# A change to a kernel

A Trainium2 kernel in Tile for eight cores. Each change is traced through the code before it is run; then its result is given, and at the end why.

## The inputs

From the reference program:

~~~python
kernel_name = 'mk_decoder_preln_d1_seqx_r8_87e9a8'
~~~

The reference program's inputs, by name, type and shape, before any split over the cores:

~~~text
x: bfloat16 [8, 128, 512]
ctx_4096: bfloat16 [8, 128, 512]
L0_attn_Wqkv: bfloat16 [512, 544]
L0_attn_Wo: bfloat16 [512, 512]
L0_ffn_A_w: bfloat16 [512, 512]
L0_ffn_B_w: bfloat16 [512, 512]
L0_ffn_Wq_w: bfloat16 [16, 512]
L0_ffn_keys: bfloat16 [64, 16]
~~~

## The kernel

This version passes the check below.

~~~python
import numpy as np
import ml_dtypes
import concourse.bass as bass
from concourse import mybir
from concourse.libnrt import PhysicalAddress
from concourse.replica_groups import get_dma_mask_from_physical, logical_to_physical_core_id
AF = mybir.ActivationFunctionType
ALU = mybir.AluOpType
AX = mybir.AxisListType
bf = mybir.dt.bfloat16
f32 = mybir.dt.float32
CORES = ("core_a", "core_b", "hbm")
NEG = -1e30
def input_shard_spec():
    return {"x": (CORES, None, None), "ctx_4096": (CORES, None, None)}
def _constants():
    n = 128
    t = np.arange(n)
    f = np.arange(64)
    ang = 2 * np.pi * np.outer(t, f) / n
    c, s = np.cos(ang), np.sin(ang)
    nyq = np.cos(np.pi * t)
    s_n = s.copy()
    s_n[:, 0] = nyq
    c_0 = c.copy()
    c_0[:, 0] = 0
    f1 = np.concatenate([c, s_n], 1)
    f2 = np.concatenate([s, c_0], 1)
    w = np.full((64, 1), 2.0)
    w[0] = 1
    g1 = np.concatenate([w * c.T / n, 2 * c.T / n], 0)
    g1[64] = nyq / n
    g2 = np.concatenate([-2 * s.T / n, 2 * s.T / n], 0)
    g2[64] = 0
    phi = 2 * np.pi * np.outer(t, t + 0.5) / 256
    dc, ds = np.cos(phi), np.sin(phi)
    ident = np.eye(n)
    tri = np.where(np.arange(64)[None, :] <= (t % 64)[:, None], 0.0, NEG)
    kaug = np.zeros((n, n))
    for h in range(4):
        v = t * 2.0 ** (-(h + 1) / 4)
        hi = v.astype(ml_dtypes.bfloat16).astype(np.float64)
        kaug[32 * h + 16] = hi
        kaug[32 * h + 17] = v - hi
    blk = np.zeros((n, 4))
    for h in range(4):
        blk[32 * h:32 * h + 16, h] = 0.25
        blk[32 * h + 16:32 * h + 18, h] = 1
    qaug = np.zeros((n, 8))
    for h in range(4):
        qaug[32 * h + 16:32 * h + 18] = 2.0 ** -np.arange(8)
    dup = np.zeros((n, n))
    dup[t % 64, t] = 1
    ones = np.full((n, n), 1.0 / 512)
    parts = dict(ident=ident, tri=tri, kaug=kaug, blk=blk, qaug=qaug, dup=dup,
                 ones=ones, f1=f1, f2=f2, dc=dc, ds=ds, dps=dc + ds, dms=dc - ds, g1=g1, g2=g2,
                 e1=(dc + ds).T / n, e2=-ds.T / n, e3=-dc.T / n)
    off, o = {}, 0
    for k, v in parts.items():
        off[k] = (o, v.shape[1])
        o += v.shape[1]
    return np.concatenate(list(parts.values()), 1).astype(ml_dtypes.bfloat16), off
def kernel(tc, ins, outs):
    nc = tc.nc
    blob, off = _constants()
    cdram = nc.inline_tensor(blob, name="cblob")
    split = off["ones"][0]
    ET = mybir.EngineType
    with tc.sbuf_pool(name="sb", bufs=1) as sb, tc.psum_pool(name="ps", bufs=1) as ps:
        bufs_of = dict(s=3, t=2, pv=1, r0=1, r1=1)
        def psum(tag, shape=(128, 512), dtype=f32):
            return ps.tile(list(shape), dtype, name=tag, tag=tag, bufs=bufs_of[tag])
        def mm(o, a, b, start=False, stop=False, more=False):
            nc.tensor.matmul(o, lhsT=a, rhs=b, start=start, stop=stop, skip_group_check=more)
        nc.scalar.preload_act_table_set("natural_log_exp_and_others")
        x = sb.tile([128, 512], bf, name="x")
        cb = sb.tile(list(blob.shape), bf, name="cb")
        w = sb.tile([128, 4, 544], bf, name="w")
        ctx = sb.tile([128, 512], bf, name="ctx")
        vlast = sb.tile([128, 512], bf, name="vlast")
        wo = sb.tile([128, 4, 512], bf, name="wo")
        at = sb.tile([128, 4, 512], bf, name="at")
        bt = sb.tile([128, 4, 512], bf, name="bt")
        wqr = sb.tile([16, 512], bf, name="wqr")
        keys = sb.tile([64, 16], bf, name="keys")
        wp = sb.tile([128, 4, 1152], bf, name="wp")
        wp32 = wp[:].rearrange("p a b -> p (a b)").bitcast(f32)
        v1 = sb.tile([128, 17], bf, name="v1")
        vlo = sb.tile([128, 2, 17], bf, name="vlo")
        every_all = sb.tile([128, 7, 512], bf, name="every")
        every = [every_all[:, i, :] for i in range(7)]
        u_ = sb.tile([128, 512], bf, name="u_")
        def const(name):
            o, n = off[name]
            return cb[:, o:o + n]
        ident = const("ident")
        wp_q = wp[:, :, 0:1024].rearrange("p k (h r) -> p k h r", r=32)
        wp_k = wp[:, :, 1024:1152].rearrange("p k (h r) -> p k h r", r=32)
        w_q = w[:, :, 0:512].rearrange("p k (h r) -> p k h r", r=16)
        nc.sync.dma_start(out=x[:], in_=ins["x"][0])
        nc.scalar.dma_start(out=cb[:, 0:split], in_=cdram[:, 0:split])
        nc.sync.dma_start(out=w[:], in_=ins["L0_attn_Wqkv"].rearrange("(k p) n -> p k n", p=128))
        nc.sync.dma_start(out=ctx[:], in_=ins["ctx_4096"][0])
        nc.sync.dma_start(out=cb[:, split:], in_=cdram[:, split:])
        nc.sync.dma_start(out=wo[:], in_=ins["L0_attn_Wo"].rearrange("(k p) n -> p k n", p=128))
        nc.sync.dma_start_transpose(out=at[:], in_=ins["L0_ffn_A_w"][:, :])
        nc.sync.dma_start_transpose(out=bt[:], in_=ins["L0_ffn_B_w"][:, :])
        atc = sb.tile([128, 4, 512], bf, name="atc")
        am = sb.tile([128, 512], f32, name="am")
        wqc = sb.tile([16, 512], bf, name="wqc")
        wm = sb.tile([16, 1], f32, name="wm")
        wj = sb.tile([16, 512], bf, name="wj")
        with tc.manual_schedule(engines={ET.PE, ET.Activation, ET.DVE, ET.Pool}):
            nc.gpsimd.memset(wp32[:, 1152:2304], 0.0)
            nc.gpsimd.memset(vlo[:], 0.0)
            nc.gpsimd.dma_start(out=vlast[:], in_=ins["ctx_4096"][0, 127:128, :].to_broadcast([128, 512]))
            nc.gpsimd.dma_start(out=wqr[:], in_=ins["L0_ffn_Wq_w"][:, :])
            nc.gpsimd.dma_start(out=keys[:], in_=ins["L0_ffn_keys"][:, :])
            nc.gpsimd.memset(every_all[:].rearrange("p a b -> p (a b)").bitcast(f32), 0.0)
            nc.gpsimd.tensor_copy(wp_q[:, 3, :, 0:16], w_q[:, 3])
            nc.gpsimd.tensor_tensor(u_[:], ctx[:], vlast[:], op=ALU.subtract)
            eps = sb.tile([128, 1], f32, name="eps")
            nc.vector.memset(eps[:], 1e-5)
            warm = sb.tile([128, 512], bf, name="warm")
            nc.vector.memset(warm[:], 0.0)
            nc.vector.memset(wp32[:, 0:1152], 0.0)
            nc.vector.memset(v1[:, 16:17], 1.0)
            def fill(p, n, cols=512):
                for i in range(n):
                    mm(p[:, 0:cols], warm[:, 0:128], warm[:, 0:cols], True, True)
            fill(psum("pv"), 8)
            def rstd_of(mv):
                nc.scalar.activation(mv[:, 3:4], mv[:, 1:2], AF.Ln, bias=eps[:])
                nc.scalar.activation(mv[:, 2:3], mv[:, 3:4], AF.Exp, scale=-0.5)
            st1 = sb.tile([128, 6], f32, name="st1")
            mv1 = sb.tile([128, 4], f32, name="mv1")
            xn = sb.tile([128, 512], bf, name="xn")
            nc.vector.bn_stats(st1[:], x[:])
            nc.vector.bn_aggr(mv1[:, 0:2], st1[:])
            rstd_of(mv1)
            nc.vector.tensor_scalar(xn[:], x[:], mv1[:, 0:1], mv1[:, 2:3], op0=ALU.subtract, op1=ALU.mult)
            xnt = sb.tile([128, 4, 128], bf, name="xnt")
            xp = psum("t", dtype=bf)
            for k in range(4):
                nc.tensor.transpose(xp[:, 128 * k:128 * k + 128], xn[:, 128 * k:128 * k + 128], ident)
            qps = [psum("s", (128, 2, 128)) for _ in range(3)] + [psum("pv", (128, 2, 128))]
            qaug = const("qaug").rearrange("p (g c) -> p g c", g=2)
            kp = psum("t", (128, 128))
            mm(kp[:], ident, const("kaug"), True)
            for c in range(4):
                mm(qps[c][:], ident, qaug[:, :, c:c + 1].to_broadcast([128, 2, 128]), True)
            for kt in range(4):
                nc.vector.tensor_copy(wp_k[:, kt, :, 0:16], w[:, kt, 512:528].unsqueeze(1).to_broadcast([128, 4, 16]))
            nc.scalar.copy(wp_q[:, 0, :, 0:16], w_q[:, 0])
            nc.vector.tensor_copy(xnt[:].rearrange("p a b -> p (a b)"), xp[:])
            nc.vector.tensor_copy(wp_q[:, 1, :, 0:16], w_q[:, 1])
            nc.vector.tensor_copy(wp_q[:, 2, :, 0:16], w_q[:, 2])
            blk = const("blk")
            for kt in range(4):
                mm(kp[:], wp[:, kt, 1024:1152], xnt[:, kt, :], False, kt == 3)
            kblk = sb.tile([128, 4, 128], bf, name="kblk")
            nc.vector.tensor_tensor(kblk[:], kp[:].unsqueeze(1).to_broadcast([128, 4, 128]),
                                    blk.unsqueeze(2).to_broadcast([128, 4, 128]), op=ALU.mult)
            qt = sb.tile([128, 2, 4, 2, 64], bf, name="qt")
            def q_pair(c, eng):
                for kt in range(4):
                    for g in range(2):
                        cc = c + 4 * g
                        mm(qps[c][:, g, :], wp[:, kt, 128 * cc:128 * cc + 128], xnt[:, kt, :], False, kt == 3 and g == 1)
                (nc.vector.tensor_copy if eng == "v" else nc.scalar.copy)(
                    qt[:, :, c, :, :], qps[c][:].rearrange("p g (l q) -> p l g q", l=2))
            def v_proj():
                vp = psum("r1")
                for kt in range(4):
                    mm(vp[:, 0:16], xnt[:, kt, :], w[:, kt, 528:544], kt == 0, kt == 3)
                nc.scalar.copy(v1[:, 0:16], vp[:, 0:16])
            def v_low():
                vd = psum("r0")
                mm(vd[:, 0:17], const("dup"), v1[:], True, True)
                nc.scalar.copy(vlo[0:64, 0, :], vd[0:64, 0:17])
                nc.scalar.copy(vlo[64:128, 1, :], vd[64:128, 0:17])
            tri = const("tri")
            units = [("hi", 0), ("hi", 1), ("lo", 0), ("hi", 2), ("hi", 3), ("lo", 1)]
            ss, nms, prs, pvs, pts = {}, {}, {}, {}, {}
            def scores(iu):
                kind, i = units[iu]
                s = ss[iu] = psum("s")
                if kind == "hi":
                    s3 = s[:].rearrange("p (h k) -> p h k", h=4)
                    mm(s3, qt[:, 1, i].rearrange("p g q -> p (g q)"), kblk[:], True)
                    mm(s3[:, :, 64:128], ident, tri.unsqueeze(1).to_broadcast([128, 4, 64]), False, True)
                    n = 4
                else:
                    s4 = s[:].rearrange("p (j h k) -> p j h k", j=2, h=4)
                    for j in range(2):
                        mm(s4[:, j], qt[:, 0, 2 * i + j].rearrange("p g q -> p (g q)"), kblk[:, :, 0:64], j == 0)
                    mm(s[:].rearrange("p (a k) -> p a k", k=64), ident, tri.unsqueeze(1).to_broadcast([128, 8, 64]), False, True)
                    n = 8
                nm = sb.tile([128, 8], bf, name="nm", bufs=3)
                nc.vector.reduce_max(nm[:, 0:n], s[:].rearrange("p (a k) -> p a k", a=n), axis=AX.X, negate=True)
                nms[iu] = (nm, n)
            def shift_exp(iu):
                s = ss[iu]
                nm, n = nms[iu]
                mm(s[:].rearrange("p (a k) -> p a k", a=n), ident,
                   nm[:, 0:n].unsqueeze(2).to_broadcast([128, n, 512 // n]), False, True, True)
                pr = prs[iu] = sb.tile([128, 512], bf, name="pr", bufs=3)
                nc.scalar.activation(pr[:], s[:], AF.Exp)
            def flip(iu, eng):
                tp = psum("t", dtype=bf)
                pt = pts[iu] = sb.tile([128, 4, 128], bf, name="pt", bufs=3)
                pf = pt[:].rearrange("p a b -> p (a b)")
                if eng == "s":
                    tq = psum("t", dtype=bf)
                for k in range(4):
                    nc.tensor.transpose((tq if eng == "s" and k > 1 else tp)[:, 128 * k:128 * k + 128],
                                        prs[iu][:, 128 * k:128 * k + 128], ident)
                if eng == "s":
                    nc.vector.tensor_copy(pf[:, 0:256], tp[:, 0:256])
                    nc.scalar.copy(pf[:, 256:512], tq[:, 256:512])
                else:
                    (nc.vector.tensor_copy if eng == "v" else nc.scalar.copy)(pf, tp[:])
            def values(iu):
                kind, i = units[iu]
                pt = pts[iu]
                if kind == "hi":
                    p, j = divmod(i, 2)
                    if p not in pvs:
                        pvs[p] = psum("pv", (128, 2, 8, 17))
                    for h in range(4):
                        mm(pvs[p][:, 1, 4 * j + h, :], pt[:, h, :], v1[:], True, True)
                else:
                    if i == 1:
                        pvs["lo"] = psum("s", (128, 2, 8, 17))
                    for b in range(4):
                        mm(pvs["lo" if i else 0][:, 0, 2 * b:2 * b + 2, :], pt[:, b, :], vlo[:], True, True)
            att = sb.tile([128, 2, 2, 2, 64], bf, name="att")
            an = sb.tile([128, 2, 2, 8, 16], bf, name="an")
            rec = sb.tile([128, 2, 2, 8, 1], f32, name="rec")
            def normalize(p, ls):
                n = 8 * (ls.stop - ls.start)
                pv = pvs["lo" if p == 1 and ls.start == 0 else p][:, ls].rearrange("p l h d -> p (l h) d")
                rc = rec[:, p, ls].rearrange("p l h d -> p (l h) d")
                nc.vector.reciprocal(rc, pv[:, :, 16:17])
                nc.vector.tensor_tensor(an[:, p, ls].rearrange("p l h d -> p (l h) d"), pv[:, :, 0:16],
                                        rc.to_broadcast([128, n, 16]), op=ALU.mult)
            def regroup(p, ls, eng):
                tp = psum("s", (128, 2, 128), bf)
                for l in range(ls.start, ls.stop):
                    nc.tensor.transpose(tp[:, l, :], an[:, p, l].rearrange("p a b -> p (a b)"), ident)
                (nc.vector.tensor_copy if eng == "v" else nc.scalar.copy)(att[:, p, :, ls], tp[:, ls].rearrange("p l (g q) -> p g l q", g=2))
            def project(p):
                for hf in range(2):
                    for g in range(2):
                        mm(r[hf][:], att[:, p, g].rearrange("p l q -> p (l q)"),
                           wo[:, p + 2 * g, 256 * hf:256 * hf + 256], False, p == 1 and g == 1)
            k12 = [sb.tile([128, 2, 256], (f32, bf)[i], name=f"k12{i}") for i in range(2)]
            us = sb.tile([128, 3, 512], bf, name="us")
            spec_ps = {}
            def spectrum(i, tag):
                m, src = (("f1", ctx), ("f2", ctx), ("dps", u_), ("dc", u_), ("ds", u_))[i]
                p = psum(tag) if isinstance(tag, str) else tag
                mm(p[:], const(m), src[:], True, True)
                spec_ps[i] = p
            def spectrum_copy(i):
                p = spec_ps[i]
                if i < 2:
                    for hf in range(2):
                        nc.scalar.copy(k12[hf][:, i, :], p[:, 256 * hf:256 * hf + 256])
                else:
                    nc.scalar.copy(us[:, i - 2, :], p[:])
            keyst = sb.tile([16, 64], bf, name="keyst")
            router = sb.tile([128, 4, 64], bf, name="router")
            both, lo, hi = slice(0, 2), slice(0, 1), slice(1, 2)
            q_pair(0, "a")
            nc.scalar.activation(wj[:], wqr[:], AF.Copy, scale=-1.0 / 512, accum_out=wm[:])
            nc.gpsimd.tensor_scalar(wqc[:], wqr[:], wm[:], None, op0=ALU.add)
            q_pair(1, "v")
            scores(0)
            q_pair(2, "a")
            scores(1)
            q_pair(3, "a")
            shift_exp(0)
            scores(2)
            v_proj()
            shift_exp(1)
            v_low()
            kpt = psum("r1", (16, 64), bf)
            nc.tensor.transpose(kpt[:], keys[:], ident[0:64, 0:64])
            nc.scalar.copy(keyst[:], kpt[:])
            flip(0, "v")
            scores(3)
            shift_exp(2)
            flip(1, "a")
            values(0)
            scores(4)
            shift_exp(3)
            flip(2, "v")
            values(1)
            scores(5)
            shift_exp(4)
            flip(3, "a")
            values(2)
            normalize(0, both)
            shift_exp(5)
            flip(4, "v")
            values(3)
            r = [psum("r0", (128, 256)), psum("r1", (128, 256))]
            for hf in range(2):
                mm(r[hf][:], ident, x[:, 256 * hf:256 * hf + 256], True)
            flip(5, "s")
            values(4)
            regroup(0, both, "a")
            normalize(1, hi)
            values(5)
            regroup(1, hi, "a")
            normalize(1, lo)
            project(0)
            regroup(1, lo, "v")
            spectrum(0, "t")
            spectrum_copy(0)
            project(1)
            spectrum(1, "t")
            spectrum_copy(1)
            rp = psum("s", (128, 4, 64))
            for k in range(4):
                mm(rp[:, k, :], wqc[:, 128 * k:128 * k + 128], keyst[:], True, True)
            spectrum(2, "t")
            amp = psum("pv")
            for k in range(4):
                mm(amp[:], const("ones"), at[:, k, :], k == 0, k == 3)
            x1c = sb.tile([128, 512], bf, name="x1c")
            st2 = sb.tile([128, 2, 6], f32, name="st2")
            mv2 = sb.tile([128, 4], f32, name="mv2")
            nmean = sb.tile([128, 1], f32, name="nmean")
            f1s = sb.tile([128, 128], bf, name="f1s")
            for hf in range(2):
                nc.vector.bn_stats(st2[:, hf, :], r[hf][:])
            nc.vector.bn_aggr(mv2[:, 0:2], st2[:].rearrange("p a b -> p (a b)"))
            rstd_of(mv2)
            nc.vector.tensor_scalar(nmean[:], mv2[:, 0:1], -1.0, None, op0=ALU.mult)
            nc.vector.tensor_scalar(x1c[:, 0:256], r[0][:], mv2[:, 0:1], None, op0=ALU.subtract)
            nc.vector.tensor_scalar(f1s[:], const("f1"), mv2[:, 2:3], None, op0=ALU.mult)
            nc.scalar.activation(x1c[:, 256:512], r[1][:], AF.Identity, bias=nmean[:])
            qfs = [psum("s", (128, 256)) for _ in range(2)]
            fill(qfs[1], 3, 256)
            for hf in range(2):
                mm(qfs[hf][:], f1s[:], x1c[:, 256 * hf:256 * hf + 256], True, True)
            for hf in range(2):
                mm(r[hf][:], ident, vlast[:, 256 * hf:256 * hf + 256], more=True)
            ctags = ("t", "t", "s", "s")
            m8 = sb.tile([128, 4, 8], f32, name="m8")
            nmx = sb.tile([128, 4], f32, name="nmx")
            rep = sb.tile([128, 4, 128], f32, name="rep")
            v9 = sb.tile([128, 4], f32, name="v9")
            ex = sb.tile([128, 4, 128], f32, name="ex")
            wt = sb.tile([128, 4, 128], bf, name="wt")
            wn = sb.tile([128, 4, 128], bf, name="wn")
            sm = sb.tile([128, 4], f32, name="sm")
            rs = sb.tile([128, 4], f32, name="rs")
            p12 = sb.tile([128, 2, 2, 256], bf, name="p12")
            corrs = {}
            qfb = sb.tile([128, 256], bf, name="qfb")
            def corr_mm(hf):
                src = qfs[hf]
                if hf:
                    nc.scalar.copy(qfb[:], src[:])
                    src = qfb
                nc.vector.tensor_tensor(p12[:, hf], src[:].unsqueeze(1).to_broadcast([128, 2, 256]), k12[hf][:], op=ALU.mult)
                for k in (2 * hf, 2 * hf + 1):
                    corrs[k] = psum(ctags[k], (128, 128))
                    c1 = slice(128 * (k % 2), 128 * (k % 2) + 128)
                    mm(corrs[k][:], p12[:, hf, 0, c1], const("g1"), True)
                    mm(corrs[k][:], p12[:, hf, 1, c1], const("g2"), False, True)
            def top8(hf):
                for k in (2 * hf, 2 * hf + 1):
                    nc.vector.max(m8[:, k, :], corrs[k][:])
            def drop8(hf, only=None):
                for k in (2 * hf, 2 * hf + 1) if only is None else (only,):
                    nc.vector.match_replace(rep[:, k, :], m8[:, k, :], corrs[k][:], -3.0e38)
            def exps(hf):
                for k in (2 * hf, 2 * hf + 1):
                    nc.vector.tensor_scalar(nmx[:, k:k + 1], m8[:, k, 0:1], -1.0, None, op0=ALU.mult)
                    nc.scalar.activation(ex[:, k, :], corrs[k][:], AF.Exp, bias=nmx[:, k:k + 1])
            def ninth(hf):
                hs = slice(2 * hf, 2 * hf + 2)
                nc.vector.reduce_max(v9[:, hs], rep[:, hs, :], axis=AX.X)
            def weights(hf):
                for k in (2 * hf, 2 * hf + 1):
                    nc.vector.scalar_tensor_tensor(wt[:, k, :], corrs[k][:], v9[:, k:k + 1], ex[:, k, :],
                                                   op0=ALU.is_ge, op1=ALU.mult, accum_out=sm[:, k:k + 1])
            def scale_w(hf):
                hs = slice(2 * hf, 2 * hf + 2)
                nc.vector.reciprocal(rs[:, hs], sm[:, hs])
                for k in (2 * hf, 2 * hf + 1):
                    nc.vector.tensor_scalar(wn[:, k, :], wt[:, k, :], rs[:, k:k + 1], None, op0=ALU.mult)
            tas, tbs = {}, {}
            def lags(hf):
                wtt = sb.tile([128, 256], bf, name="wtt", bufs=2)
                ta = psum("s", (128, 2, 256))
                tb = psum("s" if hf else "t", (128, 256))
                for k in range(2):
                    cs = slice(128 * k, 128 * k + 128)
                    wtp = psum("t", (128, 128), bf)
                    nc.tensor.transpose(wtp[:], wn[:, 2 * hf + k, :], ident)
                    nc.scalar.copy(wtt[:, cs], wtp[:])
                for k in range(2):
                    cs = slice(128 * k, 128 * k + 128)
                    mm(ta[:, 0, cs], const("dc"), wtt[:, cs], True, True)
                    mm(ta[:, 1, cs], const("dps"), wtt[:, cs], True, True)
                    mm(tb[:, cs], const("dms"), wtt[:, cs], True, True)
                tbc = sb.tile([128, 256], bf, name="tbc", bufs=2)
                nc.scalar.copy(tbc[:], tb[:])
                tas[hf], tbs[hf] = ta, tbc
            ka = sb.tile([128, 2, 2, 256], bf, name="ka")
            kb = sb.tile([128, 2, 256], bf, name="kb")
            def products(hf):
                cs = slice(256 * hf, 256 * hf + 256)
                nc.vector.tensor_tensor(ka[:, hf], tas[hf][:], us[:, 0:2, cs], op=ALU.mult)
                nc.vector.tensor_tensor(kb[:, hf], tbs[hf][:], us[:, 2, cs], op=ALU.mult)
                mm(r[hf][:], const("e1"), ka[:, hf, 0, :], more=True)
                mm(r[hf][:], const("e2"), ka[:, hf, 1, :], more=True)
                mm(r[hf][:], const("e3"), kb[:, hf], False, True, True)
            corr_mm(0)
            corr_mm(1)
            nc.scalar.copy(router[:], rp[:])
            spectrum_copy(2)
            nc.scalar.copy(am[:], amp[:])
            for k in range(4):
                nc.gpsimd.tensor_tensor(atc[:, k, :], at[:, k, :], am[:], op=ALU.subtract)
            sp3 = psum("s")
            fill(sp3, 3)
            spectrum(3, sp3)
            sp4 = psum("pv")
            fill(sp4, 3)
            spectrum(4, sp4)
            top8(0)
            exps(0)
            top8(1)
            drop8(0)
            exps(1)
            ninth(0)
            spectrum_copy(3)
            weights(0)
            drop8(1, 2)
            scale_w(0)
            drop8(1, 3)
            lags(0)
            ninth(1)
            spectrum_copy(4)
            weights(1)
            scale_w(1)
            lags(1)
            products(0)
            x2b = sb.tile([128, 512], bf, name="x2b")
            st3 = sb.tile([128, 2, 6], f32, name="st3")
            mv3 = sb.tile([128, 4], f32, name="mv3")
            x2t = sb.tile([128, 4, 128], bf, name="x2t")
            def x2_half(hf):
                nc.scalar.copy(x2b[:, 256 * hf:256 * hf + 256], r[hf][:])
                tp = psum("t", (128, 2, 128), bf)
                for k in range(2):
                    o = 256 * hf + 128 * k
                    nc.tensor.transpose(tp[:, k, :], x2b[:, o:o + 128], ident)
                return tp
            tp0 = x2_half(0)
            products(1)
            nc.vector.bn_stats(st3[:, 0, :], r[0][:])
            nc.scalar.copy(x2t[:, 0:2, :], tp0[:])
            tp1 = x2_half(1)
            nc.vector.bn_stats(st3[:, 1, :], r[1][:])
            nc.vector.bn_aggr(mv3[:, 0:2], st3[:].rearrange("p a b -> p (a b)"))
            nc.scalar.copy(x2t[:, 2:4, :], tp1[:])
            rstd_of(mv3)
            sp = psum("pv", (128, 64))
            zp = psum("s")
            for k in range(4):
                mm(sp[:], x2t[:, k, :], router[:, k, :], k == 0, k == 3)
            for k in range(4):
                mm(zp[:], x2t[:, k, :], atc[:, k, :], k == 0, k == 3)
            fill(psum("t"), 4)
            e8 = sb.tile([128, 16], f32, name="e8")
            er = sb.tile([128, 64], f32, name="er")
            nex = sb.tile([128, 1], f32, name="nex")
            ee = sb.tile([128, 64], f32, name="ee")
            ga = sb.tile([128, 64, 1], f32, name="ga")
            gs = sb.tile([128, 64, 1], f32, name="gs")
            es = sb.tile([128, 4], f32, name="es")
            gaf = ga[:].rearrange("p a b -> p (a b)")
            nc.vector.max(e8[:, 0:8], sp[:])
            nc.vector.tensor_scalar(nex[:], e8[:, 0:1], mv3[:, 2:3], -1.0, op0=ALU.mult, op1=ALU.mult)
            nc.vector.match_replace(er[:], e8[:, 0:8], sp[:], -3.0e38)
            nc.scalar.activation(ee[:], sp[:], AF.Exp, bias=nex[:], scale=mv3[:, 2:3])
            nc.vector.max(e8[:, 8:16], er[:])
            nc.vector.tensor_scalar(es[:, 2:3], mv3[:, 2:3], 2.0, None, op0=ALU.mult)
            nc.vector.scalar_tensor_tensor(gaf, sp[:], e8[:, 15:16], ee[:],
                                           op0=ALU.is_ge, op1=ALU.mult, accum_out=es[:, 0:1])
            nc.vector.reciprocal(es[:, 1:2], es[:, 0:1])
            nc.vector.tensor_scalar(gs[:].rearrange("p a b -> p (a b)"), gaf, es[:, 2:3], None, op0=ALU.mult)
            zg = sb.tile([128, 4, 16, 8], bf, name="zg")
            zt = sb.tile([128, 4, 128], bf, name="zt")
            tps = []
            def expert_out(k):
                for hf in range(2):
                    mm(r[hf][:], zt[:, k, :], bt[:, k, 256 * hf:256 * hf + 256], False, k == 3, True)
            for k in range(4):
                nc.vector.scalar_tensor_tensor(zg[:, k], zp[:, 128 * k:128 * k + 128].rearrange("p (e r) -> p e r", r=8),
                                               es[:, 1:2], gs[:, 16 * k:16 * k + 16, :].to_broadcast([128, 16, 8]),
                                               op0=ALU.mult, op1=ALU.mult)
                tp = psum("t" if k < 2 else "s", (128, 128), bf)
                nc.tensor.transpose(tp[:], zg[:, k].rearrange("p e r -> p (e r)"), ident)
                nc.scalar.copy(zt[:, k, :], tp[:])
                if k >= 2:
                    expert_out(k - 2)
            expert_out(2)
            expert_out(3)
            res = sb.tile([128, 512], bf, name="res")
            nc.vector.tensor_copy(res[:, 0:256], r[0][:])
            nc.scalar.copy(res[:, 256:512], r[1][:])
        nc.scalar.dma_start(out=outs[0][0], in_=res[:])
        with tc.collective(replica_groups=[list(range(8))], shared_outs=[e for e in every], sems=7) as cc:
            for arm in tc.SwitchCoreId([mybir.EngineType.Pool], n=256):
                rank = arm.logical % 8
                root = logical_to_physical_core_id(arm.logical - rank, arm.node_id_4, trn_type="TRN2")
                pa = PhysicalAddress.from_phys(root, node_id=arm.node_id_4)
                mask = get_dma_mask_from_physical(arm.pa.phys, root)
                if rank:
                    cc.remote_dma(every[rank - 1], res[:], remote_sem=cc.sems[rank - 1], pid=pa.pnc,
                                  routing_id=pa.rid, dma_engine_mask=mask)
                else:
                    cc.wait_entry_barrier(synchronizes=[e for e in every])
                    for r_ in range(1, 8):
                        peer = logical_to_physical_core_id(arm.logical + r_, arm.node_id_4, trn_type="TRN2")
                        cc.wait_inc(cc.sems[r_ - 1], bin(get_dma_mask_from_physical(peer, root)).count("1"),
                                    acquire=[every[r_ - 1]])
        for r_ in range(1, 8):
            (nc.sync if r_ % 2 else nc.scalar).dma_start(out=outs[0][r_], in_=every[r_ - 1])
~~~

## The check

Each version is built for the chip and then run in the instruction-level simulator with its race detector on. The run must end, and the outputs must be finite and agree with the reference within bounds. A version can fail by a data race, a semaphore race, a deadlock, NaN or inf, wrong values, a read of memory that it has not written, or a refusal by the build. The simulator fills memory that was never written with NaN and refuses most reads of bytes that still belong to an earlier tile. Tile gives a tile its slot at its first write; tiles of one tag take their slots in the order in which the code first writes them, while other ready work may be reordered; a deadlock over slots is found when the kernel is built.

## Change 1, to the kernel above

~~~diff
--- before.py
+++ after.py
@@ -82,7 +82,7 @@
         at = sb.tile([128, 4, 512], bf, name="at")
         bt = sb.tile([128, 4, 512], bf, name="bt")
         wqr = sb.tile([16, 512], bf, name="wqr")
-        keys = sb.tile([64, 16], bf, name="keys")
+        keyst = sb.tile([16, 64], bf, name="keyst")
         wp = sb.tile([128, 4, 1152], bf, name="wp")
         wp32 = wp[:].rearrange("p a b -> p (a b)").bitcast(f32)
         v1 = sb.tile([128, 17], bf, name="v1")
@@ -103,6 +103,7 @@
         nc.sync.dma_start(out=ctx[:], in_=ins["ctx_4096"][0])
         nc.sync.dma_start(out=cb[:, split:], in_=cdram[:, split:])
         nc.sync.dma_start(out=wo[:], in_=ins["L0_attn_Wo"].rearrange("(k p) n -> p k n", p=128))
+        nc.sync.dma_start(out=keyst[:], in_=ins["L0_ffn_keys"].rearrange("e r -> r e"))
         nc.sync.dma_start_transpose(out=at[:], in_=ins["L0_ffn_A_w"][:, :])
         nc.sync.dma_start_transpose(out=bt[:], in_=ins["L0_ffn_B_w"][:, :])
         atc = sb.tile([128, 4, 512], bf, name="atc")
@@ -115,7 +116,6 @@
             nc.gpsimd.memset(vlo[:], 0.0)
             nc.gpsimd.dma_start(out=vlast[:], in_=ins["ctx_4096"][0, 127:128, :].to_broadcast([128, 512]))
             nc.gpsimd.dma_start(out=wqr[:], in_=ins["L0_ffn_Wq_w"][:, :])
-            nc.gpsimd.dma_start(out=keys[:], in_=ins["L0_ffn_keys"][:, :])
             nc.gpsimd.memset(every_all[:].rearrange("p a b -> p (a b)").bitcast(f32), 0.0)
             nc.gpsimd.tensor_copy(wp_q[:, 3, :, 0:16], w_q[:, 3])
             nc.gpsimd.tensor_tensor(u_[:], ctx[:], vlast[:], op=ALU.subtract)
@@ -269,7 +269,6 @@
                         nc.scalar.copy(k12[hf][:, i, :], p[:, 256 * hf:256 * hf + 256])
                 else:
                     nc.scalar.copy(us[:, i - 2, :], p[:])
-            keyst = sb.tile([16, 64], bf, name="keyst")
             router = sb.tile([128, 4, 64], bf, name="router")
             both, lo, hi = slice(0, 2), slice(0, 1), slice(1, 2)
             q_pair(0, "a")
@@ -285,9 +284,6 @@
             v_proj()
             shift_exp(1)
             v_low()
-            kpt = psum("r1", (16, 64), bf)
-            nc.tensor.transpose(kpt[:], keys[:], ident[0:64, 0:64])
-            nc.scalar.copy(keyst[:], kpt[:])
             flip(0, "v")
             scores(3)
             shift_exp(2)
@@ -342,15 +338,19 @@
             nc.vector.tensor_scalar(x1c[:, 0:256], r[0][:], mv2[:, 0:1], None, op0=ALU.subtract)
             nc.vector.tensor_scalar(f1s[:], const("f1"), mv2[:, 2:3], None, op0=ALU.mult)
             nc.scalar.activation(x1c[:, 256:512], r[1][:], AF.Identity, bias=nmean[:])
+            nc.scalar.copy(router[:], rp[:])
+            nc.vector.tensor_copy(us[:, 0, :], spec_ps[2][:])
+            nc.scalar.copy(am[:], amp[:])
+            for k in range(4):
+                nc.gpsimd.tensor_tensor(atc[:, k, :], at[:, k, :], am[:], op=ALU.subtract)
             qfs = [psum("s", (128, 256)) for _ in range(2)]
-            fill(qfs[1], 3, 256)
             for hf in range(2):
                 mm(qfs[hf][:], f1s[:], x1c[:, 256 * hf:256 * hf + 256], True, True)
             for hf in range(2):
                 mm(r[hf][:], ident, vlast[:, 256 * hf:256 * hf + 256], more=True)
-            ctags = ("t", "t", "s", "s")
+            xt = psum("pv", (128, 4, 128))
             m8 = sb.tile([128, 4, 8], f32, name="m8")
-            nmx = sb.tile([128, 4], f32, name="nmx")
+            nmx = sb.tile([128, 4, 1], f32, name="nmx")
             rep = sb.tile([128, 4, 128], f32, name="rep")
             v9 = sb.tile([128, 4], f32, name="v9")
             ex = sb.tile([128, 4, 128], f32, name="ex")
@@ -359,161 +359,180 @@
             sm = sb.tile([128, 4], f32, name="sm")
             rs = sb.tile([128, 4], f32, name="rs")
             p12 = sb.tile([128, 2, 2, 256], bf, name="p12")
-            corrs = {}
             qfb = sb.tile([128, 256], bf, name="qfb")
-            def corr_mm(hf):
-                src = qfs[hf]
-                if hf:
-                    nc.scalar.copy(qfb[:], src[:])
-                    src = qfb
-                nc.vector.tensor_tensor(p12[:, hf], src[:].unsqueeze(1).to_broadcast([128, 2, 256]), k12[hf][:], op=ALU.mult)
-                for k in (2 * hf, 2 * hf + 1):
-                    corrs[k] = psum(ctags[k], (128, 128))
-                    c1 = slice(128 * (k % 2), 128 * (k % 2) + 128)
-                    mm(corrs[k][:], p12[:, hf, 0, c1], const("g1"), True)
-                    mm(corrs[k][:], p12[:, hf, 1, c1], const("g2"), False, True)
-            def top8(hf):
-                for k in (2 * hf, 2 * hf + 1):
-                    nc.vector.max(m8[:, k, :], corrs[k][:])
-            def drop8(hf, only=None):
-                for k in (2 * hf, 2 * hf + 1) if only is None else (only,):
-                    nc.vector.match_replace(rep[:, k, :], m8[:, k, :], corrs[k][:], -3.0e38)
-            def exps(hf):
-                for k in (2 * hf, 2 * hf + 1):
-                    nc.vector.tensor_scalar(nmx[:, k:k + 1], m8[:, k, 0:1], -1.0, None, op0=ALU.mult)
-                    nc.scalar.activation(ex[:, k, :], corrs[k][:], AF.Exp, bias=nmx[:, k:k + 1])
-            def ninth(hf):
-                hs = slice(2 * hf, 2 * hf + 2)
-                nc.vector.reduce_max(v9[:, hs], rep[:, hs, :], axis=AX.X)
-            def weights(hf):
-                for k in (2 * hf, 2 * hf + 1):
-                    nc.vector.scalar_tensor_tensor(wt[:, k, :], corrs[k][:], v9[:, k:k + 1], ex[:, k, :],
-                                                   op0=ALU.is_ge, op1=ALU.mult, accum_out=sm[:, k:k + 1])
-            def scale_w(hf):
-                hs = slice(2 * hf, 2 * hf + 2)
-                nc.vector.reciprocal(rs[:, hs], sm[:, hs])
-                for k in (2 * hf, 2 * hf + 1):
+            wtt = sb.tile([128, 4, 128], bf, name="wtt")
+            tbc = sb.tile([128, 512], bf, name="tbc")
+            ka = sb.tile([128, 2, 2, 256], bf, name="ka")
+            kb = sb.tile([128, 2, 256], bf, name="kb")
+            corrs, lag = {}, {}
+            def cross(hf, c):
+                src = qfb if hf else qfs[0]
+                nc.vector.tensor_tensor(p12[:, hf, :, c], src[:, c].unsqueeze(1).to_broadcast([128, 2, c.stop - c.start]),
+                                        k12[hf][:, :, c], op=ALU.mult)
+            def corr_mm(k):
+                corrs[k] = psum("t" if k < 2 else "s", (128, 128))
+                c1 = slice(128 * (k % 2), 128 * (k % 2) + 128)
+                mm(corrs[k][:], p12[:, k // 2, 0, c1], const("g1"), True)
+                mm(corrs[k][:], p12[:, k // 2, 1, c1], const("g2"), False, True)
+            def top8(k):
+                nc.vector.max(m8[:, k, :], corrs[k][:])
+            def drop8(k):
+                nc.vector.match_replace(rep[:, k, :], m8[:, k, :], corrs[k][:], -3.0e38)
+            def negate(h):
+                nc.scalar.mul(nmx[:, 2 * h:2 * h + 2, :], m8[:, 2 * h:2 * h + 2, 0:1], -1.0)
+            def exps(k):
+                nc.scalar.activation(ex[:, k, :], corrs[k][:], AF.Exp, bias=nmx[:, k, :])
+            def ninth(k):
+                nc.vector.reduce_max(v9[:, k:k + 1], rep[:, k, :], axis=AX.X)
+            def weights(k):
+                nc.vector.scalar_tensor_tensor(wt[:, k, :], corrs[k][:], v9[:, k:k + 1], ex[:, k, :],
+                                               op0=ALU.is_ge, op1=ALU.mult, accum_out=sm[:, k:k + 1])
+            def inv(k):
+                nc.vector.reciprocal(rs[:, k:k + 1], sm[:, k:k + 1])
+            def scale_w(k, eng):
+                if eng == "v":
                     nc.vector.tensor_scalar(wn[:, k, :], wt[:, k, :], rs[:, k:k + 1], None, op0=ALU.mult)
-            tas, tbs = {}, {}
-            def lags(hf):
-                wtt = sb.tile([128, 256], bf, name="wtt", bufs=2)
-                ta = psum("s", (128, 2, 256))
-                tb = psum("s" if hf else "t", (128, 256))
+                else:
+                    nc.scalar.mul(wn[:, k, :], wt[:, k, :], rs[:, k:k + 1])
+            def turn(k):
+                wtp = psum("t", (128, 128), bf)
+                nc.tensor.transpose(wtp[:], wn[:, k, :], ident)
+                nc.scalar.copy(wtt[:, k, :], wtp[:])
+            def dft(hf):
+                ta, tb = lag[hf]
                 for k in range(2):
                     cs = slice(128 * k, 128 * k + 128)
-                    wtp = psum("t", (128, 128), bf)
-                    nc.tensor.transpose(wtp[:], wn[:, 2 * hf + k, :], ident)
-                    nc.scalar.copy(wtt[:, cs], wtp[:])
-                for k in range(2):
-                    cs = slice(128 * k, 128 * k + 128)
-                    mm(ta[:, 0, cs], const("dc"), wtt[:, cs], True, True)
-                    mm(ta[:, 1, cs], const("dps"), wtt[:, cs], True, True)
-                    mm(tb[:, cs], const("dms"), wtt[:, cs], True, True)
-                tbc = sb.tile([128, 256], bf, name="tbc", bufs=2)
-                nc.scalar.copy(tbc[:], tb[:])
-                tas[hf], tbs[hf] = ta, tbc
-            ka = sb.tile([128, 2, 2, 256], bf, name="ka")
-            kb = sb.tile([128, 2, 256], bf, name="kb")
+                    rhs = wtt[:, 2 * hf + k, :]
+                    mm(ta[:, 0, cs], const("dc"), rhs, True, True)
+                    mm(ta[:, 1, cs], const("dps"), rhs, True, True)
+                    mm(tb[:, cs], const("dms"), rhs, True, True)
+                nc.scalar.copy(tbc[:, 256 * hf:256 * hf + 256], tb[:])
             def products(hf):
                 cs = slice(256 * hf, 256 * hf + 256)
-                nc.vector.tensor_tensor(ka[:, hf], tas[hf][:], us[:, 0:2, cs], op=ALU.mult)
-                nc.vector.tensor_tensor(kb[:, hf], tbs[hf][:], us[:, 2, cs], op=ALU.mult)
+                nc.vector.tensor_tensor(ka[:, hf], lag[hf][0][:], us[:, 0:2, cs], op=ALU.mult)
+                nc.vector.tensor_tensor(kb[:, hf], tbc[:, cs], us[:, 2, cs], op=ALU.mult)
+            def add_r(hf):
                 mm(r[hf][:], const("e1"), ka[:, hf, 0, :], more=True)
                 mm(r[hf][:], const("e2"), ka[:, hf, 1, :], more=True)
                 mm(r[hf][:], const("e3"), kb[:, hf], False, True, True)
+            def add_xt(hf):
+                for k in range(2):
+                    c = slice(128 * k, 128 * k + 128)
+                    o = xt[:, 2 * hf + k, :]
+                    mm(o, ka[:, hf, 0, c], const("e1"), more=True)
+                    mm(o, ka[:, hf, 1, c], const("e2"), more=True)
+                    mm(o, kb[:, hf, c], const("e3"), False, hf == 1 and k == 1, True)
+            lo, hi = slice(0, 128), slice(128, 256)
+            nc.scalar.copy(qfb[:], qfs[1][:])
+            cross(0, lo)
             corr_mm(0)
+            cross(0, hi)
             corr_mm(1)
-            nc.scalar.copy(router[:], rp[:])
-            spectrum_copy(2)
-            nc.scalar.copy(am[:], amp[:])
-            for k in range(4):
-                nc.gpsimd.tensor_tensor(atc[:, k, :], at[:, k, :], am[:], op=ALU.subtract)
-            sp3 = psum("s")
-            fill(sp3, 3)
-            spectrum(3, sp3)
-            sp4 = psum("pv")
-            fill(sp4, 3)
-            spectrum(4, sp4)
+            cross(1, slice(0, 256))
+            corr_mm(2)
             top8(0)
-            exps(0)
             top8(1)
             drop8(0)
+            negate(0)
+            corr_mm(3)
+            spx = psum("s")
+            spectrum(3, spx)
+            spectrum_copy(3)
+            top8(2)
+            drop8(1)
+            exps(0)
+            ninth(0)
             exps(1)
-            ninth(0)
-            spectrum_copy(3)
+            top8(3)
+            negate(1)
+            drop8(2)
+            for k in range(4):
+                mm(xt[:, k, :], x[:, 128 * k:128 * k + 128], ident, k == 0, False, k > 0)
+            for k in range(4):
+                for p in range(2):
+                    for g in range(2):
+                        mm(xt[:, k, :], wo[:, p + 2 * g, 128 * k:128 * k + 128],
+                           att[:, p, g].rearrange("p l q -> p (l q)"), more=True)
             weights(0)
-            drop8(1, 2)
-            scale_w(0)
-            drop8(1, 3)
-            lags(0)
             ninth(1)
+            exps(2)
+            drop8(3)
+            spectrum(4, spx)
+            inv(0)
+            weights(1)
+            scale_w(0, "a")
+            exps(3)
             spectrum_copy(4)
-            weights(1)
-            scale_w(1)
-            lags(1)
+            for k in range(4):
+                mm(xt[:, k, :], vlast[:, 128 * k:128 * k + 128], ident, more=True)
+            turn(0)
+            ninth(2)
+            inv(1)
+            scale_w(1, "a")
+            weights(2)
+            turn(1)
+            ninth(3)
+            inv(2)
+            lag[0] = (spx[:].rearrange("p (a b) -> p a b", a=2), psum("t", (128, 256)))
+            dft(0)
+            scale_w(2, "a")
+            weights(3)
+            turn(2)
+            inv(3)
+            scale_w(3, "v")
+            lag[1] = (psum("s", (128, 2, 256)), psum("s", (128, 256)))
+            turn(3)
             products(0)
-            x2b = sb.tile([128, 512], bf, name="x2b")
+            dft(1)
+            add_r(0)
+            add_xt(0)
             st3 = sb.tile([128, 2, 6], f32, name="st3")
             mv3 = sb.tile([128, 4], f32, name="mv3")
             x2t = sb.tile([128, 4, 128], bf, name="x2t")
-            def x2_half(hf):
-                nc.scalar.copy(x2b[:, 256 * hf:256 * hf + 256], r[hf][:])
-                tp = psum("t", (128, 2, 128), bf)
-                for k in range(2):
-                    o = 256 * hf + 128 * k
-                    nc.tensor.transpose(tp[:, k, :], x2b[:, o:o + 128], ident)
-                return tp
-            tp0 = x2_half(0)
             products(1)
             nc.vector.bn_stats(st3[:, 0, :], r[0][:])
-            nc.scalar.copy(x2t[:, 0:2, :], tp0[:])
-            tp1 = x2_half(1)
+            add_r(1)
+            add_xt(1)
+            nc.scalar.copy(x2t[:], xt[:])
             nc.vector.bn_stats(st3[:, 1, :], r[1][:])
             nc.vector.bn_aggr(mv3[:, 0:2], st3[:].rearrange("p a b -> p (a b)"))
-            nc.scalar.copy(x2t[:, 2:4, :], tp1[:])
             rstd_of(mv3)
-            sp = psum("pv", (128, 64))
-            zp = psum("s")
+            sp = psum("t", (128, 64))
+            zp = psum("s", (128, 4, 128))
             for k in range(4):
                 mm(sp[:], x2t[:, k, :], router[:, k, :], k == 0, k == 3)
-            for k in range(4):
-                mm(zp[:], x2t[:, k, :], atc[:, k, :], k == 0, k == 3)
-            fill(psum("t"), 4)
+            for c in range(4):
+                for k in range(4):
+                    mm(zp[:, c, :], atc[:, k, 128 * c:128 * c + 128], x2t[:, k, :], c == 0 and k == 0, c == 3 and k == 3, c > 0)
+            zs = sb.tile([128, 4, 128], bf, name="zs")
             e8 = sb.tile([128, 16], f32, name="e8")
             er = sb.tile([128, 64], f32, name="er")
-            nex = sb.tile([128, 1], f32, name="nex")
+            sc = sb.tile([128, 64], f32, name="sc")
             ee = sb.tile([128, 64], f32, name="ee")
-            ga = sb.tile([128, 64, 1], f32, name="ga")
-            gs = sb.tile([128, 64, 1], f32, name="gs")
+            ga = sb.tile([128, 64], f32, name="ga")
+            gs = sb.tile([128, 64, 1], bf, name="gs")
             es = sb.tile([128, 4], f32, name="es")
-            gaf = ga[:].rearrange("p a b -> p (a b)")
             nc.vector.max(e8[:, 0:8], sp[:])
-            nc.vector.tensor_scalar(nex[:], e8[:, 0:1], mv3[:, 2:3], -1.0, op0=ALU.mult, op1=ALU.mult)
+            nc.vector.tensor_scalar(sc[:], sp[:], e8[:, 0:1], None, op0=ALU.subtract)
             nc.vector.match_replace(er[:], e8[:, 0:8], sp[:], -3.0e38)
-            nc.scalar.activation(ee[:], sp[:], AF.Exp, bias=nex[:], scale=mv3[:, 2:3])
+            nc.scalar.activation(ee[:], sc[:], AF.Exp, scale=mv3[:, 2:3])
+            nc.scalar.copy(zs[:], zp[:])
+            nc.vector.tensor_scalar(es[:, 2:3], mv3[:, 2:3], 2.0, None, op0=ALU.mult)
             nc.vector.max(e8[:, 8:16], er[:])
-            nc.vector.tensor_scalar(es[:, 2:3], mv3[:, 2:3], 2.0, None, op0=ALU.mult)
-            nc.vector.scalar_tensor_tensor(gaf, sp[:], e8[:, 15:16], ee[:],
+            nc.vector.scalar_tensor_tensor(ga[:], sp[:], e8[:, 15:16], ee[:],
                                            op0=ALU.is_ge, op1=ALU.mult, accum_out=es[:, 0:1])
             nc.vector.reciprocal(es[:, 1:2], es[:, 0:1])
-            nc.vector.tensor_scalar(gs[:].rearrange("p a b -> p (a b)"), gaf, es[:, 2:3], None, op0=ALU.mult)
-            zg = sb.tile([128, 4, 16, 8], bf, name="zg")
+            nc.vector.tensor_scalar(gs[:].rearrange("p a b -> p (a b)"), ga[:], es[:, 1:2], es[:, 2:3],
+                                    op0=ALU.mult, op1=ALU.mult)
             zt = sb.tile([128, 4, 128], bf, name="zt")
-            tps = []
-            def expert_out(k):
-                for hf in range(2):
+            gx = [psum("s", (128, 2, 128)) for _ in range(2)]
+            for k in range(4):
+                mm(gx[k // 2][:, k % 2, :], gs[:, 16 * k:16 * k + 16, :].to_broadcast([128, 16, 8]), ident, True, True)
+            for j in range(2):
+                nc.vector.tensor_tensor(zt[:, 2 * j:2 * j + 2, :], gx[j][:], zs[:, 2 * j:2 * j + 2, :], op=ALU.mult)
+            for hf in range(2):
+                for k in range(4):
                     mm(r[hf][:], zt[:, k, :], bt[:, k, 256 * hf:256 * hf + 256], False, k == 3, True)
-            for k in range(4):
-                nc.vector.scalar_tensor_tensor(zg[:, k], zp[:, 128 * k:128 * k + 128].rearrange("p (e r) -> p e r", r=8),
-                                               es[:, 1:2], gs[:, 16 * k:16 * k + 16, :].to_broadcast([128, 16, 8]),
-                                               op0=ALU.mult, op1=ALU.mult)
-                tp = psum("t" if k < 2 else "s", (128, 128), bf)
-                nc.tensor.transpose(tp[:], zg[:, k].rearrange("p e r -> p (e r)"), ident)
-                nc.scalar.copy(zt[:, k, :], tp[:])
-                if k >= 2:
-                    expert_out(k - 2)
-            expert_out(2)
-            expert_out(3)
             res = sb.tile([128, 512], bf, name="res")
             nc.vector.tensor_copy(res[:, 0:256], r[0][:])
             nc.scalar.copy(res[:, 256:512], r[1][:])
~~~

### Trace

1. Hunks in order.
   - `keys` is replaced by `keyst` [16, 64], filled by a sync DMA from a rearranged DRAM view. The pool DMA, the "r1" tile `kpt`, its transpose and its copy go.
   - The copies of `rp`, `spec_ps[2]` and `amp`, and the Pool subtractions, move ahead of `qfs`. `fill(qfs[1], ...)` goes.
   - `xt` takes tag "pv". `nmx` becomes [128, 4, 1].
   - The correlation helpers go from per half to per k. `spx` (tag "s") holds spectra 3 and 4 and then the first lag transform. `lo, hi` are rebound.
   - x2 transposed is accumulated in `xt`, replacing `x2_half`. `sp` moves to "t".
   - `zp` comes out transposed, and `gx` expands the gates through the PE.

2. `keyst`: who writes it before `mm(rp[:, k, :], wqc[...], keyst[:], True, True)`? `nc.sync.dma_start(out=keyst[:], in_=ins["L0_ffn_keys"].rearrange("e r -> r e"))` covers all 16 × 64 elements, with `keyst[r, e] = keys[e, r]`, the same content as the old PE transpose. The source's last dim steps 16 elements. The Trainium skill says a strided last dim lowers to one descriptor per element: 1024 two-byte runs over 16 engines, about 64 each, far below 65,535. That is slow, not illegal by that rule. Whether the builder wants an explicit permission for it is not on the printed lines, so some risk remains.

3. "r1" now holds `vp`, then `r[1]`. `vp` is read by `nc.scalar.copy(v1[:, 0:16], ...)`, which precedes `r`'s first write, so one slot suffices.

4. Tag "s", 3 slots. At `qfs`, `rp` has been read by the moved `nc.scalar.copy(router[:], rp[:])`, and the regroup tiles were copied earlier. `qfs[0]` and `qfs[1]` take two slots. `corrs[2]` is first written in `corr_mm(2)`, after `nc.scalar.copy(qfb[:], qfs[1][:])` and `cross(0, hi)`, the last readers of both. Then `corrs[2]`, `corrs[3]` and `spx` fill all three. The next "s" tiles are `lag[1]`'s pair, first written in `dft(1)`. Before it in the code come `weights(2)`, `weights(3)` and `products(0)`, the last readers of `corrs[2]`, `corrs[3]` and `spx`. `zp` needs one slot and the lag pair may hold two; then `gx` needs two after `nc.scalar.copy(zs[:], zp[:])`. Each release precedes the demand in program order, so no cycle forms here.

5. Tag "t", 2 slots. Spectrum 2's tile is drained by `nc.vector.tensor_copy(us[:, 0, :], spec_ps[2][:])` before `corr_mm(0)`. `corrs[0]` and `corrs[1]` fill both slots. `turn(0)` wants one: `weights(0)` and `weights(1)`, the last readers, both stand before it. `turn(1)` takes the other. `lag[0]`'s second tile is first written in `dft(0)`, after both `wtt` copies. Then `turn(2)`, `turn(3)` and `sp` have free slots.

6. Tag "pv", 1 slot: `amp` is read by `nc.scalar.copy(am[:], amp[:])` before `xt`'s first matmul. `xt` is never displaced, because `sp` left the tag. It is 4 × 128 × 4 = 2048 bytes, exactly one bank.

7. Is any correlation value read before it is written?
   - k = 0: `top8(0)`, `drop8(0)`, `negate(0)` (after `top8(1)`, so both m8 columns exist), `exps(0)`, `ninth(0)`, `weights(0)`, `inv(0)`, `scale_w(0, "a")`, `turn(0)`.
   - k = 1: `drop8(1)`, `exps(1)`, `ninth(1)`, `weights(1)`, `inv(1)`, `scale_w`, `turn(1)`.
   - k = 3: `top8(3)`, `negate(1)`, `drop8(3)`, `exps(3)`, `ninth(3)`, `weights(3)`, `inv(3)`, `scale_w(3, "v")`, `turn(3)`.
   - k = 2 is likewise complete.

   `p12[:, hf, :, c]` is [128, 2, 128] or [128, 2, 256], matching `k12[hf][:, :, c]`. `corr_mm(1)` reads columns 128–255 only after `cross(0, hi)`.

8. `spx` is used three times. Does spectrum 4 overwrite spectrum 3 too early? `spectrum_copy(3)` reads it before `spectrum(4, spx)`, and `spectrum_copy(4)` before `dft(0)`. It is one tile, so Tile orders these WAR pairs. Its view [128, 2, 256] matches `us[:, 0:2, cs]`.

9. `lo, hi` rebinding: the earlier `normalize` and `regroup` calls received the old slices as arguments and have already executed. Harmless.

10. `xt` accumulation: the `k == 0` matmul starts and clears the whole bank's bits. For k = 1 to 3 the bits are clear, so they overwrite; there is no second start, and later matmuls add. Terms: `x`ᵀ; `wo`ᵀ·`att`, the transpose of `project`; `vlast`ᵀ; `ka`ᵀ·`e1`, the transpose of e1ᵀ·ka, and likewise e2 and e3. Every term of `r` before the experts appears once. `att`, `x` and `vlast` are not rewritten. The stop comes at hf = 1, k = 1, before the `x2t` copy. Could the group check object to a close made under `skip_group_check`? The printed lines do not show that check's bookkeeping; the Trainium skill allows synchronised reads inside a group. `zp` follows the same pattern, with one start at c = 0, k = 0.

11. `r`: `add_r(0)` ends before `bn_stats(st3[:, 0, :], r[0][:])`; `add_r(1)` before the second. Expert matmuls come after both, so the statistics are of x2 alone.

12. Router and experts: `sc = sp - max`, then Exp with scale rstd equals the old exp(rstd·sp − rstd·max). `gs` carries ga·es1·es2, the same product formerly split between `gs` and `zg`. `zp[:, c, :]` is atcᵀ·x2ᵀ, feature by token. `gx` gives row m = e·8 + r of chunk k as `gs[token, 16k + e]`, matching the feature order. `gx` j holds chunks 2j and 2j+1, as `zs[:, 2 * j:2 * j + 2, :]` does. The bf16 rounding of `gs` and `zs` is about one part in 500, on sums formed in fp32.

13. Operand legality: each new DVE two-input operation has at most one PSUM tensor (`gx` with `zs`, `lag` with `us`, `tbc` with `us`). Pool reads `at` and `am`, both SBUF. `nc.scalar.mul(..., rs[:, k:k + 1])` gives a [128, 1] scale, which ACTIVATE accepts. The stationary operand `gs[...].to_broadcast([128, 16, 8])` is 128 columns with a zero step; steps along the partition are free in the encoding, and only the wrapper's shape check is unseen.

14. Weighing: slots, order and algebra close. The riskiest new access is the multi-use `spx`, closed by `spectrum_copy(4)` standing before `dft(0)`. What remains is a possible refusal, of the strided DMA, the 3-D stationary operand or the group bookkeeping, none supported by a printed line. The forecast is a pass.

Verdict before the run: it passes the check (chance of passing: 75 in 100).

### Result

The version was refused by the build.

~~~text
AssertionError: matmul: the stationary operand (lhsT) lowers to [[64, 128], [1, 16], [0, 8]], which must be a [K, M] pattern with exactly one free dimension (got 3 dims including the partition dim); slice or rearrange lhsT so its free dims merge (the compiler back end: "RHS AP can only have one free dimension")
~~~

## Trying a fix

The message prints the stationary operand as [[64, 128], [1, 16], [0, 8]]: 128 partitions at the 64-element row step of `gs`, then 16 experts at step 1, then 8 repeats at step 0. It comes from `gs[:, 16 * k:16 * k + 16, :].to_broadcast([128, 16, 8])`, which the change made the `lhsT` of the `gx` matmuls. Two free dims merge only if the outer step is the inner count times the inner step; here 8 * 0 = 0, not 1. Step 13 counted 128 columns but left this shape rule open. A repair can supply 128 stored columns per chunk, with the gates stationary here so that they come out transposed. Expanding where `gs` is written keeps one DVE instruction and permits a plain slice as `lhsT`. The other new stationary operands, slices of `x`, `wo`, `vlast`, `ka`, `kb` and `atc`, have one free dim each.

~~~diff
--- before.py
+++ after.py
@@ -511,5 +511,5 @@
             ee = sb.tile([128, 64], f32, name="ee")
             ga = sb.tile([128, 64], f32, name="ga")
-            gs = sb.tile([128, 64, 1], bf, name="gs")
+            gs = sb.tile([128, 512], bf, name="gs")
             es = sb.tile([128, 4], f32, name="es")
             nc.vector.max(e8[:, 0:8], sp[:])
@@ -523,10 +523,10 @@
                                            op0=ALU.is_ge, op1=ALU.mult, accum_out=es[:, 0:1])
             nc.vector.reciprocal(es[:, 1:2], es[:, 0:1])
-            nc.vector.tensor_scalar(gs[:].rearrange("p a b -> p (a b)"), ga[:], es[:, 1:2], es[:, 2:3],
-                                    op0=ALU.mult, op1=ALU.mult)
+            nc.vector.tensor_scalar(gs[:].rearrange("p (e r) -> p e r", r=8), ga[:].unsqueeze(2).to_broadcast([128, 64, 8]),
+                                    es[:, 1:2], es[:, 2:3], op0=ALU.mult, op1=ALU.mult)
             zt = sb.tile([128, 4, 128], bf, name="zt")
             gx = [psum("s", (128, 2, 128)) for _ in range(2)]
             for k in range(4):
-                mm(gx[k // 2][:, k % 2, :], gs[:, 16 * k:16 * k + 16, :].to_broadcast([128, 16, 8]), ident, True, True)
+                mm(gx[k // 2][:, k % 2, :], gs[:, 128 * k:128 * k + 128], ident, True, True)
             for j in range(2):
                 nc.vector.tensor_tensor(zt[:, 2 * j:2 * j + 2, :], gx[j][:], zs[:, 2 * j:2 * j + 2, :], op=ALU.mult)
~~~

Each `lhsT` slice of `gs` now has one free dim of 128 contiguous elements, and column 8e + r holds expert e, so `gx` gets the same values. `gs` grows from 128 to 1024 bytes per partition, a small addition. The zero step stays only on a DVE input, as for `blk` earlier. The remaining risk is a later fault the build hid, chiefly the group bookkeeping of `xt` and `zp`; a pass is more likely. Chance of passing: 77 in 100.

The patched version stopped with an error in the simulator.

~~~text
concourse.bass_interp.WorkerFailure: Worker process crashed during simulation: 1 (exit code 1), 2 (exit code 1), 3 (exit code 1), 4 (exit code 1), 5 (exit code 1), 6 (exit code 1), 7 (exit code 1), 8 (exit code 1)
Worker 1 raised RuntimeError: Attempt to read from psum tensor pv_444 but that data is in the middle of an accumulation group.
(The other workers' errors are in this exception's `raised`, and on stderr.)
~~~

### A second try, on top of the first

The first try mended the stationary operand: the build passes, and a fault it hid now shows. The message refuses a read of `pv_444` inside an open group. The tile is likely `xt`, the "pv" tile that `nc.scalar.copy(x2t[:], xt[:])` reads, since `amp` closes its group with a checked stop. `xt` opens at k = 0 with the check on, but its only stop, at hf = 1, k = 1, passes `True` as `more`, so `skip_group_check` leaves the group open. Step 10 asked about exactly this. `zp` has the same slip: a checked start at c = 0, k = 0, then a skipped stop at c = 3, k = 3. A repair can use one checked group per bank. Dropping `more` throughout both groups follows `qps`, whose start covers both halves and whose stop covers one; `r` differs, being added to after its close.

~~~diff
--- before.py
+++ after.py
@@ -420,7 +420,7 @@
                     c = slice(128 * k, 128 * k + 128)
                     o = xt[:, 2 * hf + k, :]
-                    mm(o, ka[:, hf, 0, c], const("e1"), more=True)
-                    mm(o, ka[:, hf, 1, c], const("e2"), more=True)
-                    mm(o, kb[:, hf, c], const("e3"), False, hf == 1 and k == 1, True)
+                    mm(o, ka[:, hf, 0, c], const("e1"))
+                    mm(o, ka[:, hf, 1, c], const("e2"))
+                    mm(o, kb[:, hf, c], const("e3"), False, hf == 1 and k == 1)
             lo, hi = slice(0, 128), slice(128, 256)
             nc.scalar.copy(qfb[:], qfs[1][:])
@@ -448,10 +448,10 @@
             drop8(2)
             for k in range(4):
-                mm(xt[:, k, :], x[:, 128 * k:128 * k + 128], ident, k == 0, False, k > 0)
+                mm(xt[:, k, :], x[:, 128 * k:128 * k + 128], ident, k == 0)
             for k in range(4):
                 for p in range(2):
                     for g in range(2):
                         mm(xt[:, k, :], wo[:, p + 2 * g, 128 * k:128 * k + 128],
-                           att[:, p, g].rearrange("p l q -> p (l q)"), more=True)
+                           att[:, p, g].rearrange("p l q -> p (l q)"))
             weights(0)
             ninth(1)
@@ -465,5 +465,5 @@
             spectrum_copy(4)
             for k in range(4):
-                mm(xt[:, k, :], vlast[:, 128 * k:128 * k + 128], ident, more=True)
+                mm(xt[:, k, :], vlast[:, 128 * k:128 * k + 128], ident)
             turn(0)
             ninth(2)
@@ -504,5 +504,5 @@
             for c in range(4):
                 for k in range(4):
-                    mm(zp[:, c, :], atc[:, k, 128 * c:128 * c + 128], x2t[:, k, :], c == 0 and k == 0, c == 3 and k == 3, c > 0)
+                    mm(zp[:, c, :], atc[:, k, 128 * c:128 * c + 128], x2t[:, k, :], c == 0 and k == 0, c == 3 and k == 3)
             zs = sb.tile([128, 4, 128], bf, name="zs")
             e8 = sb.tile([128, 16], f32, name="e8")
~~~

Both tiles now have one checked start and one checked stop before their reads. The "lo" branch of `scores` already starts on j = 0 and continues unchecked-free on j = 1, so a checked matmul outside the started columns is accepted; `qps` shows a stop on part of a bank closing it. Flags and sums do not change. The risk is that start and stop on different quarters is not accepted, or that an untested later value is wrong. A pass is likelier. Chance of passing: 80 in 100.

The patched version passed the check.

The runs bear out both causes: the operand with one free dim got through the build, and closing the groups with the check on ended the refusal of the read. The first patch cures the build fault. The second changes no start flag, stop flag or sum: the matmuls do the same work as before, and only the simulator's group check is quieted. Neither `zp`'s edits nor the dropped mid-group `more` flags were tested alone, nor was a chip used. The forecast's "continues unchecked-free on j = 1" should read "continues with the check on".

## Why change 1 failed

Two rules decide the case. The build's message gives the first: a stationary operand may have one free dimension. The kernel before the change kept it, since its `to_broadcast` matmul views all stand as `rhs`.

The two runs bear out the second: a group opened by a checked start has to be closed by a checked stop before the simulator lets it be read. A stop flag passed together with `skip_group_check=True` does not close it in that bookkeeping. Before the change, the matmuls with `more` only added to a bank whose group a checked stop had already closed: `shift_exp` after the last matmul of `scores`, and the additions to `r` after `project(1)`. The changed `xt` and `zp` used `more` between the opening and the close. A checked start on one part of a bank may be followed by checked matmuls on its other parts, as in the "lo" branch of `scores`.

On a chip. The build refuses this version, so no program exists and nothing reaches a chip.

The trace in hindsight. Step 13 went wrong. It saw the zero step and closed with "steps along the partition are free in the encoding, and only the wrapper's shape check is unseen". The Trainium skill's element steps along the partition describe operands generally; they do not promise that a stationary operand may have several free dims. The kernel before the change offered a sign: every `to_broadcast` in a matmul there is the third argument of `mm`, such as `qaug[:, :, c:c + 1].to_broadcast([128, 2, 128])`, while stationary `qt` slices are flattened first by `rearrange`.

Step 10 asked the right question about a close made under `skip_group_check` and then let it go by citing synchronised reads inside a group. That answers for the hardware, not for the simulator's check. Comparing with `r` and `shift_exp`, where a checked stop comes before any `more`, would have shown that no printed group was read after a skipped stop alone. Step 14 listed both refusals as possible, then dismissed them as "none supported by a printed line". The strided key DMA, which it also feared, stands unchanged in the patched version, and that version passes.

To carry over. When a change puts a broadcast or multi-dimensional view in the `lhsT` place of a matmul, work out its steps and check that the free dims merge into one; a zero-step inner dim behind a nonzero outer step does not. When it opens an accumulation group with the check on, close it with the check on before the first read.
